# Router-context product computed transposed on the tensor engine, staged through SBUF and turned back, with re-spaced filler matmuls

A Trainium2 kernel in raw Bass, reviewed for correctness before it was run.

## The reference

~~~python
import numpy as np
import jax
import jax.numpy as jnp
def _softmax(x, axis=-1):
    return jax.nn.softmax(x, axis=axis)
def _gelu(x):
    return jax.nn.gelu(x, approximate=True)
def _silu(x):
    return jax.nn.silu(x)
def _sigmoid(x):
    return jax.nn.sigmoid(x)
def _layernorm(x, axis=-1, eps=1e-05):
    m = jnp.mean(x, axis=axis, keepdims=True)
    v = jnp.var(x, axis=axis, keepdims=True)
    return (x - m) / jnp.sqrt(v + eps)
def _scatter_add(tgt, idx, src, axis=0):
    return tgt.at[idx].add(src)
def _segment_sum(src, seg, n):
    return jax.ops.segment_sum(src, seg, n)
kernel_name = 'mk_decoder_postln_d1_seqx_r8_3b9038'
def setup_inputs(seed: int=0):
    np.random.seed(seed)
    _w = jnp.asarray
    def _rec_inputs():
        import jax
        import jax.numpy as jnp
        _rk = jax.random.key(seed)
        x = -0.000125 + 0.9999 * jax.random.normal(jax.random.fold_in(_rk, 1), (4, 256, 256), jnp.float32)
        _lenS = 256 - jax.random.randint(jax.random.fold_in(_rk, 7), (4,), 0, max(1, 256 // 4) + 1, jnp.int32)
        _lenS2 = 256 - jax.random.randint(jax.random.fold_in(_rk, 8), (4,), 0, max(1, 256 // 4) + 1, jnp.int32)
        itok_BxS_13_99985 = jax.random.randint(jax.random.fold_in(_rk, 11), (4, 256), 13, 99986, jnp.int32)
        _ctx_2048P = jax.random.normal(jax.random.fold_in(_rk, 12), (4, 16, 256), jnp.float32)
        _ctx_2048c = jax.random.dirichlet(jax.random.fold_in(_rk, 512), 0.3 * jnp.ones((16,), jnp.float32), (4, 256))
        _ctx_2048t = jnp.einsum('bsk,bkd->bsd', _ctx_2048c, _ctx_2048P)
        _ctx_2048t = _ctx_2048t * jax.lax.rsqrt(jnp.mean(jnp.square(_ctx_2048t)) + 1e-12) * 0.953939
        ctx_2048 = 6.82029e-06 + 0.0200006 * (_ctx_2048t + 0.3 * jax.random.normal(jax.random.fold_in(_rk, 612), (4, 256, 256), jnp.float32))
        return (x, itok_BxS_13_99985, ctx_2048)
    x, itok_BxS_13_99985, ctx_2048 = _rec_inputs()
    def _L0_attn_setup():
        import jax, jax.numpy as jnp
        import numpy as np
        HIDDEN = 256
        NUM_HEADS = 16
        HEAD_DIM = HIDDEN // NUM_HEADS
        RANK = 64
        BATCH = 1
        SEQ = 256
        key = jax.random.key(seed)
        k1, k2, k3, k4, k5 = jax.random.split(key, 5)
        s_in = 0.02
        return {'hidden_states': jax.random.normal(k1, (BATCH, SEQ, HIDDEN), jnp.float32), 'Wq': jax.random.normal(k2, (RANK, HIDDEN), jnp.float32) * s_in, 'Wk': jax.random.normal(k3, (RANK, HIDDEN), jnp.float32) * s_in, 'Wv': jax.random.normal(k4, (HIDDEN, HIDDEN), jnp.float32) * s_in, 'Wo': jax.random.normal(k5, (HIDDEN, HIDDEN), jnp.float32) * s_in}
    _L0_attn_all = _L0_attn_setup()
    _L0_attn_in = {k: v for k, v in _L0_attn_all.items() if k in ('Wq', 'Wk', 'Wv', 'Wo')}
    del _L0_attn_all
    def _L0_xattn_setup():
        import jax, jax.numpy as jnp
        import numpy as np
        B, S, D = (4, 512, 256)
        E = 4
        F = 1024 // E
        VOCAB = 12500
        key = jax.random.key(seed)
        k1, k2, k3, k4, k5 = jax.random.split(key, 5)
        hidden_states = jax.random.normal(k1, (B, S, D), dtype=jnp.float32)
        token_ids = jax.random.randint(k2, (B, S), 0, VOCAB, dtype=jnp.int64)
        Wg = jax.random.normal(k3, (E, F, D), dtype=jnp.float32) * 0.02
        Wu = jax.random.normal(k4, (E, F, D), dtype=jnp.float32) * 0.02
        Wd = jax.random.normal(k5, (E, D, F), dtype=jnp.float32) * 0.02
        return {'hidden_states': hidden_states, 'token_ids': token_ids, 'Wg': Wg, 'Wu': Wu, 'Wd': Wd}
    _L0_xattn_all = _L0_xattn_setup()
    _L0_xattn_in = {k: v for k, v in _L0_xattn_all.items() if k in ()}
    del _L0_xattn_all
    def _L0_ffn_setup():
        import jax, jax.numpy as jnp
        import numpy as np
        D_MODEL = 256
        D_FF = 1024
        N_EXPERTS = 4
        B, S = (2, 256)
        key = jax.random.key(seed)
        ks = jax.random.split(key, 6)
        scale = 0.02
        return {'hidden_states': jax.random.normal(ks[0], (B, S, D_MODEL), dtype=jnp.float32), 'Wr': jax.random.normal(ks[1], (D_MODEL, N_EXPERTS), dtype=jnp.float32) * scale, 'br': jnp.zeros((N_EXPERTS,), dtype=jnp.float32), 'Wg': jax.random.normal(ks[2], (N_EXPERTS, D_MODEL, D_FF), dtype=jnp.float32) * scale, 'Wu': jax.random.normal(ks[3], (N_EXPERTS, D_MODEL, D_FF), dtype=jnp.float32) * scale, 'Wd': jax.random.normal(ks[4], (N_EXPERTS, D_FF, D_MODEL), dtype=jnp.float32) * scale}
    _L0_ffn_all = _L0_ffn_setup()
    _L0_ffn_in = {k: v for k, v in _L0_ffn_all.items() if k in ('Wr', 'br', 'Wg', 'Wu', 'Wd')}
    del _L0_ffn_all
    return {'x': x, 'itok_BxS_13_99985': itok_BxS_13_99985, 'ctx_2048': ctx_2048, 'L0_attn_Wq': _L0_attn_in['Wq'], 'L0_attn_Wk': _L0_attn_in['Wk'], 'L0_attn_Wv': _L0_attn_in['Wv'], 'L0_attn_Wo': _L0_attn_in['Wo'], 'L0_ffn_Wr': _L0_ffn_in['Wr'], 'L0_ffn_br': _L0_ffn_in['br'], 'L0_ffn_Wg': _L0_ffn_in['Wg'], 'L0_ffn_Wu': _L0_ffn_in['Wu'], 'L0_ffn_Wd': _L0_ffn_in['Wd']}
def reference(x, itok_BxS_13_99985, ctx_2048, L0_attn_Wq, L0_attn_Wk, L0_attn_Wv, L0_attn_Wo, L0_ffn_Wr, L0_ffn_br, L0_ffn_Wg, L0_ffn_Wu, L0_ffn_Wd):
    import jax
    import jax.numpy as jnp
    def _L0_attn_ref(hidden_states, Wq, Wk, Wv, Wo):
        import jax, jax.numpy as jnp
        import numpy as np
        HIDDEN = 256
        NUM_HEADS = 16
        HEAD_DIM = HIDDEN // NUM_HEADS
        RANK = 64
        BATCH = 1
        SEQ = 256
        b, s, _ = hidden_states.shape
        qf = hidden_states @ Wq.T
        kf = hidden_states @ Wk.T
        head_f = jnp.ones((NUM_HEADS, RANK), hidden_states.dtype)
        scores = jnp.einsum('hr,bir,bjr->bhij', head_f, qf, kf)
        attn = jax.nn.softmax(scores.astype(jnp.float32), axis=-1).astype(hidden_states.dtype)
        v = (hidden_states @ Wv.T).reshape(b, s, NUM_HEADS, HEAD_DIM).transpose(0, 2, 1, 3)
        out = jnp.einsum('bhij,bhjd->bhid', attn, v)
        out = out.transpose(0, 2, 1, 3).reshape(b, s, HIDDEN)
        return out @ Wo.T
    def _L0_xattn_ref(hidden_states, token_ids, Wg, Wu, Wd):
        import jax, jax.numpy as jnp
        import numpy as np
        B, S, D = (4, 512, 256)
        E = 4
        F = 1024 // E
        VOCAB = 12500
        tokens_per_expert = VOCAB // E
        tid = jnp.clip(token_ids, 0, VOCAB - 1)
        expert_ids = jnp.minimum(tid // tokens_per_expert, E - 1)
        out = jnp.zeros_like(hidden_states)
        for e in range(E):
            g = jax.nn.silu(jnp.einsum('bsd,fd->bsf', hidden_states, Wg[e]))
            u = jnp.einsum('bsd,fd->bsf', hidden_states, Wu[e])
            y = jnp.einsum('bsf,df->bsd', g * u, Wd[e])
            out = jnp.where((expert_ids == e)[..., None], y, out)
        return out
    def _L0_ffn_ref(hidden_states, Wr, br, Wg, Wu, Wd):
        import jax, jax.numpy as jnp
        import numpy as np
        D_MODEL = 256
        D_FF = 1024
        N_EXPERTS = 4
        B, S = (2, 256)
        b, s, d = hidden_states.shape
        x = hidden_states.reshape(-1, d)
        logits = x @ Wr + br
        probs = jax.nn.softmax(logits, axis=-1)
        top_w, top_idx = jax.lax.top_k(probs, 1)
        g = jnp.einsum('td,edf->tef', x, Wg)
        u = jnp.einsum('td,edf->tef', x, Wu)
        h = jax.nn.silu(g) * u
        y = jnp.einsum('tef,efd->ted', h, Wd)
        sel = jnp.take_along_axis(y, top_idx[:, :, None], axis=1)[:, 0]
        out = sel * top_w
        return out.reshape(b, s, d)
    x = _layernorm(x + _L0_attn_ref(x, L0_attn_Wq, L0_attn_Wk, L0_attn_Wv, L0_attn_Wo), axis=-1)
    x = _layernorm(x + _L0_xattn_ref(x, itok_BxS_13_99985, ctx_2048, ctx_2048, ctx_2048), axis=-1)
    x = _layernorm(x + _L0_ffn_ref(x, L0_ffn_Wr, L0_ffn_br, L0_ffn_Wg, L0_ffn_Wu, L0_ffn_Wd), axis=-1)
    return x
_drawn_inputs = setup_inputs
def setup_inputs(seed=0):
    import zlib
    import numpy as np
    out = dict(_drawn_inputs(seed))
    spreads = {'L0_ffn_br': (0.0, 0.8)}
    factors = {'L0_attn_Wq': 6.098,
     'L0_attn_Wk': 5.497,
     'L0_attn_Wv': 4.701,
     'L0_attn_Wo': 4.74,
     'L0_ffn_Wr': 5.688,
     'L0_ffn_Wg': 4.804,
     'L0_ffn_Wu': 4.728,
     'L0_ffn_Wd': 4.749}
    for name, (base, spread) in spreads.items():
        noise = np.random.default_rng([zlib.crc32(name.encode()), seed]).standard_normal(out[name].shape)
        drawn = base * np.exp(spread * noise) if base else spread * noise
        out[name] = jnp.asarray(drawn.astype(out[name].dtype))
    for name, factor in factors.items():
        out[name] = (out[name] * factor).astype(out[name].dtype)
    return out
~~~

## The kernel before

This version passed the check below.

Parts that the change does not touch are left out, as marked.

~~~python
from contextlib import ExitStack
import numpy as np
import concourse.bass as bass
from concourse import mybir
ALU = mybir.AluOpType
ACT = mybir.ActivationFunctionType
AX = mybir.AxisListType
F32 = mybir.dt.float32
F32R = mybir.dt.float32r
BF16 = mybir.dt.bfloat16
I32 = mybir.dt.int32
P = 128
D = 256
DK = D // P
BATCH, SEQ = 4, 256
TOKENS = BATCH * SEQ
CHUNKS = TOKENS // P
RANK = 64
E = 4
VOCAB = 12500
PER_EXPERT = VOCAB // E
F = 1024
NQ = 4
FQ = F // NQ
T = (TOKENS + E * (P - 1)) // P
EPS = 1e-5
FAR = float(1 << 20)
LOG, TOK, ROW = D, D + E, 264
XL = D + E
QKW = DK * 2 * RANK
REGION = TOKENS
BLOCKS2 = E * (REGION // P) + 1
PIECE = 512
GU = DK * 2 * FQ
CHUNK = GU + (FQ // P) * D
SLOTS = 3
CW = E + D + E
EARLY = 3
LATE = T - EARLY
SORTED = BATCH - 1
ROUTED = 7
WHOLE1 = -(-(TOKENS - E * (P - 1)) // P)
BLOCKS = E * CHUNKS
GROUPS = [(0, 3), (3, 5), (5, 7), (7, 9), (9, 11)]
ADDED_BY_PE = (T - 2, T - 1)
GROUP_OF = {t: n for n, (a, b) in enumerate(GROUPS) for t in range(a, b)}
GROUP_ENDING = {b - 1: n for n, (a, b) in enumerate(GROUPS)}
def route_kernel(nc, aw, xT_in, x_in, ids_in, wr_in, br_in, ctx_in, ctxn_in, wffn_in, out):
    scr1 = nc.dram_tensor("x1_sorted", (T * P, ROW), F32).ap()
    scr2 = nc.dram_tensor("x2_sorted", (BLOCKS2 * P, ROW), F32).ap()
    with ExitStack() as ctx:
        def sb(name, shape, dt=F32):
            return ctx.enter_context(nc.sbuf_tensor(name, shape, dt))
        def sem(name):
            return ctx.enter_context(nc.semaphore(name))
# ... lines 56 to 65 left out
        ones_f = sb("ones_f", [P, P])
        wrc = sb("wrc", [P, DK, E])
        br_all = sb("br_all", [P, E])
        logit = sb("logit", [P, T, E])
# ... lines 70 to 74 left out
        padrow = sb("padrow", [P, ROW])
        ident = sb("ident", [P, P])
        below = sb("below", [P, P], BF16)
        ones = sb("ones", [P, P], BF16)
# ... lines 79 to 92 left out
        ge1 = sb("ge1", [P, E + 1, CHUNKS])
        m1 = sb("m1", [P, CHUNKS, E], BF16)
        m1cum = sb("m1cum", [P, CHUNKS + 1, E], BF16)
        pos1 = sb("pos1", [P, CHUNKS, E])
        key1 = sb("key1", [P, CHUNKS])
        moved = sb("moved", [P, CHUNKS])
        slot1 = sb("slot1", [P, CHUNKS], I32)
        m2 = sb("m2", [P, T, E + 1], BF16)
        base8 = sb("base8", [P, T + 2, E + 1], BF16)
        prio2 = sb("prio2", [P, T, E])
        pos2 = sb("pos2", [P, T, E + 1])
        slot2 = sb("slot2", [P, T], I32)
        valid = sb("valid", [P, T])
        nrs2 = sb("nrs2", [P, T])
        whole = sb("whole", [P, BLOCKS])
        nth = sb("nth", [P, BLOCKS])
        flags = sb("flags", [P, 3, BLOCKS])
        count3 = sb("count3", [P, 3, BLOCKS])
        slot_of = sb("slot_of", [P, BLOCKS])
        shift = sb("shift", [P, BLOCKS + 1])
        step_of = sb("step_of", [P, BLOCKS])
        block_no = sb("block_no", [P, T])
        past = sb("past", [P, T, E - 1])
        expert = sb("expert", [P, T])
        off1 = sb("off1", [P, T], I32)
        off2 = sb("off2", [P, T], I32)
        row2 = sb("row2", [P, T], I32)
        outidx = sb("outidx", [P, T], I32)
        negmax = sb("negmax", [P, 2, 2])
        esum = sb("esum", [P, 2, 2])
        rinv = sb("rinv", [P, 2, 2])
        stats = sb("stats", [P, 2, 6])
        mv = sb("mv", [P, 2, 2, 2])
        rstd = sb("rstd", [P, 2, 2])
        lmax = sb("lmax", [P, T])
        lw = sb("lw", [P, T, E + 1])
        lwmax = sb("lwmax", [P, T])
        lexp = sb("lexp", [P, T, E])
        lsum = sb("lsum", [P, T])
        topw = sb("topw", [P, T])
        reach = rows[:, T - 3, 0:CHUNKS * BLOCKS].rearrange("p (c j) -> p c j", c=CHUNKS)
        has_slot = rows[:, T - 2:T, :].rearrange("p t c -> p (t c)")[:, 0:T * BLOCKS].rearrange("p (t j) -> p t j", t=T)
        cut = [0]
        def carve(n):
            cut[0] += n
            return arena[:, cut[0] - n:cut[0]]
        xT = carve(DK * TOKENS).rearrange("p (k n) -> p k n", k=DK)
        awt = carve(DK * (2 * RANK + 2 * D))
        wqk = awt[:, 0:DK * 2 * RANK].rearrange("p (k n) -> p k n", k=DK)
        wv = awt[:, 256:256 + DK * D].rearrange("p (k n) -> p k n", k=DK)
        woT = awt[:, 768:768 + DK * D].rearrange("p (k n) -> p k n", k=DK)
        wvo = carve(DK * D).rearrange("p (k n) -> p k n", k=DK)
        zt = carve(2 * 2 * D).rearrange("p (b c d) -> p b c d", b=2, c=2)
        at = carve(2 * 2 * SEQ).rearrange("p (b i j) -> p b i j", b=2, i=2)
        aT = carve(2 * 2 * SEQ).rearrange("p (b j i) -> p b j i", b=2, j=2)
        qk = carve(2 * 2 * SEQ).rearrange("p (b w i) -> p b w i", b=2, w=2)[0:RANK]
        acc = arena[:, 0:T * D].rearrange("p (t d) -> p t d", t=T)
        is_slot = arena[:, T * D:T * D + T * BLOCKS].rearrange("p (t j) -> p t j", t=T)
        HALF = E * CHUNK
        CTXN, CTX = E * DK * D, E * DK * CW
        phase2 = w_hi[:, HALF + CTXN:HALF + CTXN + CTX + 4 * D].bitcast(F32)
        ctx_f = phase2[:, 0:CTX]
        ctx4 = ctx_f.rearrange("p (e k n) -> p e k n", e=E, k=DK)
        x1T = [phase2[:, CTX + i * D:CTX + (i + 1) * D] for i in range(2)]
        h1T = [phase2[:, CTX + (2 + i) * D:CTX + (3 + i) * D] for i in range(2)]
        ctxn = w_hi[:, HALF:HALF + CTXN].bitcast(F32).rearrange("p (e k f) -> p e k f", e=E, k=DK)
        def x2s(t, part):
            o = t * 2 * D + part * D
            return xr[:, o:o + D]
        bank = [ctx.enter_context(nc.psum_tensor(f"bank{i}", [P, 512], F32)) for i in range(8)]
        pQK, pZ, pS, pT, pR1, pW = bank[0], bank[1], bank[2:4], bank[4], bank[6], bank[7]
        pO = [bank[5], bank[7]]
        pX, pG, pH, pY = [bank[0], bank[7]], [bank[1], bank[5]], bank[2], [bank[3], bank[4]]
        pR = bank[6][:, 0:(T + 2) * (E + 1)].rearrange("p (t e) -> p t e", e=E + 1)
        pWrSum, pBr, pM = bank[5][:, 0:E], bank[5][:, 8:8 + E], pR1[:, 160:160 + E * DK * E]
        fX = [bank[0], bank[7]]
        fA, fH, fY = [bank[1], bank[5]], [bank[2], bank[6]], [bank[3], bank[4]]
        d_aqk, d_avo, d_xT0, d_xT, d_x, d_ids, d_wr = (
            sem(n) for n in ("d_aqk", "d_avo", "d_xT0", "d_xT", "d_x", "d_ids", "d_wr"))
        d_init1, d_init2 = sem("d_init1"), sem("d_init2")
        d_chunk = [sem(f"d_chunk{i}") for i in range(SLOTS)]
        d_rows = [sem(f"d_rows{t}") for t in range(T)]
        d_scat1, d_scat2, d_out = [sem(f"d_scat1_{i}") for i in range(2)], [sem(f"d_scat2_{i}") for i in range(2)], sem("d_out")
        d_ctx = sem("d_ctx")
        consts = sem("consts")
        pad_ready = sem("pad_ready")
        wvo_done, wvo_copied = sem("wvo_done"), sem("wvo_copied")
        m1_ready, r1_done, route1 = sem("m1_ready"), sem("r1_done"), sem("route1")
        qk_done, z_done, s_done, t_done, o_done = (sem(n) for n in ("qk_done", "z_done", "s_done", "t_done", "o_done"))
        qk_copied, z_copied, exp_done, aT_copied = (sem(n) for n in ("qk_copied", "z_copied", "exp_done", "aT_copied"))
        negmax_ready, o_read = sem("negmax_ready"), sem("o_read")
        var_ready, rstd_ready, row_ready = sem("var_ready"), sem("rstd_ready"), sem("row_ready")
        split_hi, split_lo = sem("split_hi"), sem("split_lo")
        dve_step = sem("dve_step")
        x_done, xhi_done, xlo_done, g_done = (sem(n) for n in ("x_done", "xhi_done", "xlo_done", "g_done"))
        silu_done, h_done, ht_done, hhi_done, hlo_done = (
            sem(n) for n in ("silu_done", "h_done", "ht_done", "hhi_done", "hlo_done"))
        y_done, y_read = sem("y_done"), sem("y_read")
        d_ctxn = sem("d_ctxn")
        br_done, wrc_ready, m_done, router = (
            sem(n) for n in ("br_done", "wrc_ready", "m_done", "router"))
        aggr_ready, x1_copied, h1_copied = sem("aggr_ready"), sem("x1_copied"), sem("h1_copied")
        aggr2_ready, rstd2_ready = sem("aggr2_ready"), sem("rstd2_ready")
        pool_step, valid_step, valid_ready = sem("pool_step"), sem("valid_step"), sem("valid_ready")
        y_evicted = sem("y_evicted")
        nrs_ready, shift2_ready = sem("nrs_ready"), sem("shift2_ready")
        x2_ready, nmr_ready = sem("x2_ready"), sem("nmr_ready")
        mask_ready, r_done, slot_ready = (sem(n) for n in ("mask_ready", "r_done", "slot_ready"))
        tables, row_table = sem("tables"), sem("row_table")
        lexp_done, topw_ready = sem("lexp_done"), sem("topw_ready")
        out_ready = sem("out_ready")
        LN1, LN3 = 0, CHUNKS
        PIECES = CHUNK // PIECE
        def pieces_to(n):
            return n * PIECES
        def piece_list(n):
            got = []
            for i in range(PIECES):
                q, e = divmod(n, E)
                o = ((q % 2) * E + e) * CHUNK + i * PIECE
                got.append((stage[:, n % SLOTS, i * PIECE:(i + 1) * PIECE], w_hi[:, o:o + PIECE], w_lo[:, o:o + PIECE]))
            return got
        all_pieces = [(n, i) + p for n in range(NQ * E) for i, p in enumerate(piece_list(n))]
        Q_PIECES = E * PIECES
        ACT_SPLITS = [2, 1, 3, 2, 2, 2]
        POOL_SPLITS = [4, 0, 0, 0, 8]
        assert sum(ACT_SPLITS) == sum(POOL_SPLITS) == Q_PIECES
        share = [0, 1, 1, 2, 1, 2, 1, 2, 1, 1, 0]
        assert sum(share) == Q_PIECES and len(share) == T
        def quarter_pieces(q, t):
            a = q * Q_PIECES + sum(share[:t])
            return range(a, a + share[t])
        CONSTS = 23
        items = [(q, t) for q in range(NQ) for t in range(T)]
        block = ctx.enter_context(nc.Block())
        @block.sync
        def _(sp):
            xT_rows = xT_in.rearrange("p (k n) -> p k n", k=DK)
            def load_chunk(n):
                if n >= SLOTS:
                    sp.wait_ge(split_lo, pieces_to(n - SLOTS + 1))
                sp.dma_start(stage[:, n % SLOTS, :], wffn_in[n]).then_inc(d_chunk[n % SLOTS], 16)
            sp.dma_start(awt[:, 0:QKW], aw[:, 0:QKW]).then_inc(d_aqk, 16)
            sp.dma_start(xT[:, :, 0:SEQ], xT_rows[:, :, 0:SEQ]).then_inc(d_xT0, 16)
            sp.dma_start(awt[:, QKW:], aw[:, QKW:]).then_inc(d_avo, 16)
            sp.dma_start(xT[:, :, SEQ:], xT_rows[:, :, SEQ:]).then_inc(d_xT, 16)
            load_chunk(0)
            sp.dma_start(buf[:, 0:CHUNKS, 0:D], x_in.rearrange("p (c d) -> p c d", c=CHUNKS)).then_inc(d_x, 16)
            sp.wait_ge(pad_ready, 1)
            sp.dma_start(scr1[WHOLE1 * P:T * P, :].rearrange("(p r) c -> p r c", p=P),
                         padrow[:].unsqueeze(1).broadcast_to([P, T - WHOLE1, ROW])).then_inc(d_init1, 16)
            load_chunk(1)
            sp.dma_start(ctxn, ctxn_in.rearrange("p (e k f) -> p e k f", e=E, k=DK)).then_inc(d_ctxn, 16)
            load_chunk(2)
            sp.dma_start(ctx4[:, :, :, E:E + D], ctx_in.rearrange("p (e k d) -> p e k d", e=E, k=DK)).then_inc(d_ctx, 16)
            load_chunk(3)
            pads2 = scr2.rearrange("(p r) c -> p r c", p=P)
            HALF2 = BLOCKS2 // 2
# ... lines 251 to 283 left out
        def _(pool):
# ... lines 285 to 289 left out
            const(g.memset(padrow[:], 0.0))
            const(g.memset(ident[:], 1.0))
            const(g.memset(below[:], 1.0))
            const(g.memset(ones[:], 1.0))
# ... lines 294 to 318 left out
            g.memset(padrow[:, TOK:TOK + 1], FAR).then_inc(pad_ready, 1)
            const(g.affine_select(out=ident[:], in_=ident[:], compare_op=ALU.is_equal, fill=0.0, base=0,
                                  pattern=[[-1, P]], channel_multiplier=1))
            const(g.affine_select(out=below[:], in_=below[:], compare_op=ALU.is_gt, fill=0.0, base=0,
# ... lines 323 to 391 left out
                for t in range(T):
                    if q < NQ - 1:
                        for k in quarter_pieces(q + 1, t):
                            split(k)
            root(LN3, 0, 0)
            for t in range(T):
                if t + 1 < T:
                    root(LN3 + t + 1, (t + 1) % 2, 0)
                pool.wait_ge(out_ready, t + 1)
                g.indirect_dma_start(out=out, out_offset=bass.IndirectOffsetOnAxis(ap=outidx[:, t:t + 1], axis=0),
                                     in_=buf[:, t, 0:D], in_offset=None, bounds_check=TOKENS - 1,
                                     oob_is_err=False).then_inc(d_out, 16)
        @block.tensor
        def _(pe):
            mm, tr = nc.tensor.matmul, nc.tensor.transpose
            def split_mm(dst, xhi, xlo, whi, wlo, start, stop):
                mm(dst, xhi, whi, start=start, stop=False)
                mm(dst, xhi, wlo, start=False, stop=False)
                return mm(dst, xlo, whi, start=False, stop=stop)
            idle_rhs = ones[:].unsqueeze(1).broadcast_to([P, 4, P])
            def idle_products(n):
                for _ in range(n):
                    mm(bank[2][:, :].rearrange("p (a b) -> p a b", a=4), ones[:], idle_rhs, start=True, stop=True)
            def qk_of(b):
                if b >= 1:
                    pe.wait_ge(qk_copied, 2 * b)
                for k in range(DK):
                    last = mm(pQK[:, 0:SEQ], wqk[:, k, :], xT[:, k, b * SEQ:(b + 1) * SEQ],
                              start=k == 0, stop=k == DK - 1)
                last.then_inc(qk_done, 1)
            pe.wait_ge(consts, CONSTS)
            idle_products(2)
            pe.wait_ge(d_aqk, 16)
            pe.wait_ge(d_xT0, 16)
            qk_of(0)
            pe.wait_ge(d_avo, 16)
            for d in range(DK):
                for k in range(DK):
                    last = mm(pW[:, d * D:(d + 1) * D], wv[:, k, d * P:(d + 1) * P], woT[:, k, :],
                              start=k == 0, stop=k == DK - 1)
            last.then_inc(wvo_done, 1)
            pe.wait_ge(consts, CONSTS)
            pe.wait_ge(m1_ready, CHUNKS)
            R1 = pR1[:, 0:CHUNKS * E]
            mm(R1, below[:], m1[:].rearrange("p c e -> p (c e)"), start=True, stop=False)
            mm(R1, ones[:], m1cum[:, 0:CHUNKS, :].rearrange("p c e -> p (c e)"), start=False, stop=True)
            mm(pR1[:, 64:64 + E], ones[:], m1cum[:, CHUNKS, :], start=True, stop=True)
            mm(pR1[:, 72:72 + E], ones[:], m1cum[:, 2 * SORTED, :], start=True, stop=True).then_inc(r1_done, 1)
            pe.wait_ge(d_wr, 32)
            for k in range(DK):
                mm(pWrSum, ones_f[:], wr[:, k, :], start=k == 0, stop=k == DK - 1)
            mm(pBr, one_row[:], br[:], start=True, stop=True).then_inc(br_done, 1)
            def ctx_router():
                pe.wait_ge(d_ctxn, 16)
                pe.wait_ge(wrc_ready, 1)
                pe.wait_ge(route1, 1)
                for e in range(E):
                    for f in range(DK):
                        o = (e * DK + f) * E
                        for k in range(DK):
                            last = mm(pM[:, o:o + E], ctxn[:, e, k, f * P:(f + 1) * P], wrc[:, k, :],
                                      start=k == 0, stop=k == DK - 1)
                last.then_inc(m_done, 1)
            def z_of(b):
                pe.wait_ge(wvo_copied, 1)
                if b >= 1:
                    pe.wait_ge(z_copied, b)
                for i in range(2):
                    for k in range(DK):
                        o = b * SEQ + i * P
                        last = mm(pZ[:, i * D:(i + 1) * D], xT[:, k, o:o + P], wvo[:, k, :],
                                  start=k == 0, stop=k == DK - 1)
                last.then_inc(z_done, 1)
            def scores(b):
                pe.wait_ge(qk_copied, 2 * (b + 1))
                if b >= 2:
                    pe.wait_ge(exp_done, 2 * (b - 1))
                for i in range(2):
                    last = mm(pS[b % 2][:, i * SEQ:(i + 1) * SEQ], qk[:, b % 2, 0, i * P:(i + 1) * P],
                              qk[:, b % 2, 1, :], start=True, stop=True)
                last.then_inc(s_done, 1)
            def turn(b):
                pe.wait_ge(exp_done, 2 * (b + 1))
                if b >= 1:
                    pe.wait_ge(aT_copied, b)
                for j in range(2):
                    for i in range(2):
                        last = tr(pT[:, j * SEQ + i * P:j * SEQ + (i + 1) * P],
                                  at[:, b % 2, i, j * P:(j + 1) * P], ident[:])
                last.then_inc(t_done, 1)
            def mix(b):
                pe.wait_ge(aT_copied, b + 1)
                pe.wait_ge(z_copied, b + 1)
                pe.wait_ge(wrc_ready, 1)
                for i in range(2):
                    if b >= 1:
                        pe.wait_ge(o_read, 2 * (b - 1) + i + 1)
                    for j in range(2):
                        last = mm(pO[i][:, 0:D], aT[:, b % 2, j, i * P:(i + 1) * P],
                                  zt[:, b % 2, j, :], start=j == 0, stop=j == 1)
                    last.then_inc(o_done, 1)
            z_of(0)
            scores(0)
            pe.wait_ge(d_xT, 16)
            qk_of(1)
            z_of(1)
            scores(1)
            for b in range(BATCH):
                turn(b)
                if b + 2 < BATCH:
                    qk_of(b + 2)
                mix(b)
                if b + 2 < BATCH:
                    z_of(b + 2)
                    scores(b + 2)
            ctx_router()
            offs = {}
            def ctx_off(t):
                offs[t] = pe.value_load(off1[0:1, t:t + 1], min_val=0, max_val=(E - 1) * DK * CW)
                return offs[t]
            def tx(t):
                pe.wait_ge(d_rows[t], 16)
                if t >= 2:
                    pe.wait_ge(x1_copied, t - 1)
                for k in range(DK):
                    last = tr(pX[t % 2][:, k * P:(k + 1) * P], rows[:, t, k * P:(k + 1) * P], ident[:])
                last.then_inc(x_done, 1)
            def up(t):
                off = offs[t]
                pe.wait_ge(x1_copied, t + 1)
                if t >= 2:
                    pe.wait_ge(h_done, t - 1)
                for k in range(DK):
                    last = mm(pG[t % 2][:, 0:E + D], x1T[t % 2][:, k * P:(k + 1) * P], ctx_f[:, bass.ds(off + k * CW, E + D)],
                              start=k == 0, stop=k == DK - 1)
                last.then_inc(g_done, 1)
                if t + 1 < T:
                    ctx_off(t + 1)
            def th(t):
                pe.wait_ge(h_done, t + 1)
                if t >= 1:
                    pe.wait_ge(h1_copied, t)
                for k in range(DK):
                    last = tr(pH[:, k * P:(k + 1) * P], hid[:, t % 2, k * P:(k + 1) * P], ident[:])
                last.then_inc(ht_done, 1)
            def down(t):
                if t >= 2:
                    pe.wait_ge(y_read, t - 1)
                if t in ADDED_BY_PE:
                    pe.wait_ge(silu_done, t + 1)
                    mm(pY[t % 2][:, 0:D + E], ident[:], rows[:, t, 0:XL], start=True, stop=False)
                pe.wait_ge(h1_copied, t + 1)
                off = offs.pop(t)
                for k in range(DK):
                    last = mm(pY[t % 2][:, 0:D + E], h1T[t % 2][:, k * P:(k + 1) * P],
                              ctx_f[:, bass.ds(off + (k * CW + E), D + E)],
                              start=k == 0 and t not in ADDED_BY_PE, stop=k == DK - 1)
                last.then_inc(y_done, 1)
            def rank(n):
                a, b = GROUPS[n]
                pe.wait_ge(mask_ready, n + 1)
                mm(pR[:, a:b, :], below[:], m2[:, a:b, :], start=False, stop=False, skip_group_check=True)
                for s in range(a, b):
                    end = T + 2 if s < ROUTED else T + 1
                    last = mm(pR[:, s + 1:end, :], ones[:], m2[:, s:s + 1, :].broadcast_to([P, end - s - 1, E + 1]),
                              start=False, stop=s == T - 1, skip_group_check=True)
                last.then_inc(r_done, 1)
            pe.wait_ge(d_ctx, 16)
            pe.wait_ge(router, 2)
            pe.wait_ge(tables, 1)
            pe.wait_ge(route1, 1)
            mm(pR[:, :, :], ones[:], base8[:], start=True, stop=False, skip_group_check=True)
            pe.wait_ge(o_read, CHUNKS)
            ctx_off(0)
            idle_products(2)
            tx(0)
            for i in range(T + 2):
                if i + 1 < EARLY or EARLY < i + 1 < T:
                    tx(i + 1)
                if i < T:
                    up(i)
                if i + 1 == EARLY:
                    tx(i + 1)
                if 1 <= i <= T:
                    th(i - 1)
                if i == 7:
                    rank(0)
                if i == 9:
                    rank(1)
                if 2 <= i:
                    down(i - 2)
                if i == 10:
                    rank(2)
            idle_products(8)
            rank(3)
            idle_products(3)
            def ftx(t):
                pe.wait_ge(d_rows[t], 32)
                if t >= 2:
                    pe.wait_ge(xlo_done, t - 1)
                for k in range(DK):
                    last = tr(fX[t % 2][:, k * P:(k + 1) * P], rows[:, t, k * P:(k + 1) * P], ident[:])
                last.then_inc(x_done, 1)
            def w_off(j):
                t = items[j][1]
                offs[j] = pe.value_load(off2[0:1, t:t + 1], min_val=0, max_val=(E - 1) * CHUNK)
                return offs[j]
            def fup(j):
                q, t = items[j]
                off = w_off(j)
                if t == 0:
                    pe.wait_ge(split_lo, (q + 1) * Q_PIECES)
                if q == 0:
                    pe.wait_ge(xlo_done, t + 1)
                if j >= 2:
                    pe.wait_ge(h_done, T + j - 1)
                for k in range(DK):
                    w = bass.ds(off + ((q % 2) * E * CHUNK + k * 2 * FQ), 2 * FQ)
                    last = split_mm(fA[j % 2][:, :], x2s(t, 0)[:, k * P:(k + 1) * P], x2s(t, 1)[:, k * P:(k + 1) * P],
                                    w_hi[:, w], w_lo[:, w], k == 0, k == DK - 1)
                last.then_inc(g_done, 1)
            def fth(j):
                pe.wait_ge(h_done, T + j + 1)
                if j >= 2:
                    pe.wait_ge(hlo_done, j - 1)
                for k in range(FQ // P):
                    last = tr(fH[j % 2][:, k * P:(k + 1) * P], hid[:, (T + j) % 2, k * P:(k + 1) * P], ident[:])
                last.then_inc(ht_done, 1)
            def fdown(j):
                q, t = items[j]
                pe.wait_ge(hlo_done, j + 1)
                if j >= 2:
                    pe.wait_ge(y_read, T + j - 1)
                b = j % 2
                off = offs.pop(j)
                for k in range(FQ // P):
                    w = bass.ds(off + ((q % 2) * E * CHUNK + GU + k * D), D)
                    last = split_mm(fY[j % 2][:, 0:D], hT[:, b, 0, k * P:(k + 1) * P], hT[:, b, 1, k * P:(k + 1) * P],
                                    w_hi[:, w], w_lo[:, w], k == 0, k == FQ // P - 1)
                last.then_inc(y_done, 1)
            pe.wait_ge(tables, 2)
            ftx(0)
            rank(4)
            for i in range(len(items) + 2):
                if i == EARLY:
                    fth(i - 1)
                    fdown(i - 2)
                    pe.wait_ge(tables, 3)
                    ftx(i)
                    ftx(i + 1)
                    fup(i)
                else:
                    if i + 1 < T and i + 1 != EARLY:
                        ftx(i + 1)
                    if i < len(items):
                        fup(i)
                    if 1 <= i <= len(items):
                        fth(i - 1)
                    if i >= 2:
                        fdown(i - 2)
        @block.scalar
        def _(act):
            a = nc.scalar.activation
            act.dma_start(ids[:], ids_in).then_inc(d_ids, 16)
            act.dma_start(wr[:], wr_in.rearrange("p (k n) -> p k n", k=DK)).then_inc(d_wr, 16)
            act.dma_start(br[:], br_in).then_inc(d_wr, 16)
            def copy_qk(b):
                act.wait_ge(qk_done, b + 1)
                if b >= 2:
                    act.wait_ge(s_done, b - 1)
                for w in range(2):
                    a(qk[:, b % 2, w, :], pQK[w * RANK:(w + 1) * RANK, 0:SEQ], ACT.Copy).then_inc(qk_copied, 1)
            def copy_z(b):
                act.wait_ge(z_done, b + 1)
                if b >= 2:
                    act.wait_ge(o_done, 2 * (b - 1))
                a(zt[:, b % 2, :, :].rearrange("p c d -> p (c d)"), pZ[:, :], ACT.Copy).then_inc(z_copied, 1)
            def exps(b):
                act.wait_ge(negmax_ready, b + 1)
                if b >= 2:
                    act.wait_ge(t_done, b - 1)
                for i in range(2):
                    a(at[:, b % 2, i, :], pS[b % 2][:, i * SEQ:(i + 1) * SEQ], ACT.Exp, bias=negmax[:, b % 2, i:i + 1],
                      accum_out=esum[:, b % 2, i:i + 1]).then_inc(exp_done, 1)
            def split(k):
                n, _, src, hi, _ = all_pieces[k]
                act.wait_ge(d_chunk[n % SLOTS], 16 * (n // SLOTS + 1))
                if n >= E:
                    act.wait_ge(y_done, T + (n // E - 1) * T)
                a(hi, src, ACT.Copy).then_inc(split_hi, 1)
            act.wait_ge(consts, CONSTS)
            a(gate[:, 0, 0:1], ones_f[:, 0:1], ACT.Exp)
            done = [0]
            def splits(n):
                for _ in range(n):
                    split(done[0])
                    done[0] += 1
            copy_qk(0)
            copy_z(0)
            splits(ACT_SPLITS[0])
            copy_qk(1)
            exps(0)
            copy_z(1)
            splits(ACT_SPLITS[1])
            for b in range(BATCH):
                act.wait_ge(t_done, b + 1)
                if b >= 2:
                    act.wait_ge(o_done, 2 * (b - 1))
                a(aT[:, b % 2, :, :].rearrange("p j i -> p (j i)"), pT[:, :], ACT.Copy).then_inc(aT_copied, 1)
                if b + 1 < BATCH:
                    exps(b + 1)
                if b + 2 < BATCH:
                    copy_qk(b + 2)
                splits(ACT_SPLITS[2 + b])
                if b + 2 < BATCH:
                    copy_z(b + 2)
            assert done[0] == Q_PIECES
            a(gate[:, 0, 0:1], ones_f[:, 0:1], ACT.Silu)
            act.wait_ge(wrc_ready, 1)
            a(ctx4[:, :, :, 0:E], wrc[:].unsqueeze(1).broadcast_to([P, E, DK, E]), ACT.Copy).then_inc(router, 1)
            act.wait_ge(m_done, 1)
            a(ctx4[:, :, :, E + D:CW], pM.rearrange("p (e k n) -> p e k n", e=E, k=DK), ACT.Copy).then_inc(router, 1)
            def x1copy(t):
                act.wait_ge(x_done, t + 1)
                if t >= 2:
                    act.wait_ge(g_done, t - 1)
                a(x1T[t % 2], pX[t % 2][:, 0:D], ACT.Copy).then_inc(x1_copied, 1)
            def silu(t):
                act.wait_ge(g_done, t + 1)
                if t >= 2:
                    act.wait_ge(h_done, t - 1)
                a(rows[:, t, LOG:LOG + E], pG[t % 2][:, 0:E], ACT.Copy)
                a(gate[:, t % 2, :], pG[t % 2][:, E:E + D], ACT.Silu).then_inc(silu_done, 1)
            def h1copy(t):
                act.wait_ge(ht_done, t + 1)
                if t >= 2:
                    act.wait_ge(y_done, t - 1)
                a(h1T[t % 2], pH[:, 0:D], ACT.Copy).then_inc(h1_copied, 1)
            def norm2(t):
                act.wait_ge(shift2_ready, t + 1)
                a(buf[:, t, 0:D], buf[:, t, 0:D], ACT.Identity, bias=nmr2[:, t:t + 1],
                  scale=rstd2[:, t:t + 1]).then_inc(x2_ready, 1)
            def shift2(n):
                s, e = GROUPS[n]
                act.wait_ge(rstd2_ready, n + 1)
                a(nrs2[:, s:e], rstd2[:, s:e], ACT.Copy, scale=-1.0).then_inc(nrs_ready, 1)
                act.wait_ge(nrs_ready, n + 1)
                for t in range(s, e):
                    a(nmr2[:, t:t + 1], mv2[:, t, 0:1], ACT.Identity, scale=nrs2[:, t:t + 1]).then_inc(shift2_ready, 1)
            def evict(t):
                act.wait_ge(y_done, t + 1)
                a(buf[:, t, 0:XL], pY[t % 2][:, 0:XL], ACT.Copy).then_inc(y_evicted, 1)
            SHIFT_AT = {6: 0, 9: 1, 10: 2}
            NORMS_AT = {7: (0, 1), 8: (2,), 9: (3, 4), 10: (5, 6)}
            x1copy(0)
            for i in range(T + 1):
                if i + 1 < EARLY or EARLY < i + 1 < T:
                    x1copy(i + 1)
                if i < T:
                    silu(i)
                if i + 1 == EARLY:
                    x1copy(i + 1)
                if 1 <= i:
                    h1copy(i - 1)
                if i in SHIFT_AT:
                    shift2(SHIFT_AT[i])
                for t in NORMS_AT.get(i, ()):
                    norm2(t)
            for t in ADDED_BY_PE:
                evict(t)
            for n in range(GROUP_OF[ROUTED], len(GROUPS)):
                shift2(n)
                for t in range(*GROUPS[n]):
                    norm2(t)
            def fxhi(t):
                act.wait_ge(x_done, T + t + 1)
                a(x2s(t, 0), fX[t % 2][:, 0:D], ACT.Copy).then_inc(xhi_done, 1)
            def fsilu(j):
                act.wait_ge(g_done, T + j + 1)
                act.wait_ge(h_done, T + j - 1)
                a(gate[:, (T + j) % 2, :], fA[j % 2][:, 0:FQ], ACT.Silu).then_inc(silu_done, 1)
            def fhhi(j):
                act.wait_ge(ht_done, T + j + 1)
                act.wait_ge(y_done, T + j - 1)
                a(hT[:, j % 2, 0, :], fH[j % 2][:, 0:FQ], ACT.Copy).then_inc(hhi_done, 1)
            def norm_row(t):
                act.wait_ge(nmr_ready, t + 1)
# ... lines 779 to 805 left out
        def _(dve):
# ... lines 807 to 844 left out
            v.tensor_copy(br_all[:], pBr)
            v.scalar_tensor_tensor(out=wrc[:], in0=pWrSum.unsqueeze(1).broadcast_to([P, DK, E]), scalar=-1.0 / D,
                                   in1=wr[:], op0=ALU.mult, op1=ALU.add).then_inc(wrc_ready, 1)
            def maxes(b):
# ... lines 849 to 1080 left out
def kernel(**inputs):
# ... lines 1082 to 1111 left out
    args = [nc.dram_tensor(n, a.shape, mybir.dt.from_np(a.dtype), kind="ExternalInput").ap() for n, a in arrays.items()]
    out = nc.dram_tensor("out_tokens", (TOKENS, D), F32, kind="ExternalOutput").ap()
# ... lines 1114 to 1117 left out
~~~

## The change

The product of the context and the centred router weights used sixteen small matmuls, each loading a 128-column block of the context as the stationary operand for four output columns. The new version keeps the four-column router weights stationary and streams the context 512 columns at a time into two PSUM banks, so four matmuls suffice. The scalar engine copies the four-row results to SBUF, and eight small transposes put them in the layout that the rest of the kernel already reads. Filler matmuls are added and moved so that the tensor engine stays busy across its waits.

~~~diff
--- before.py
+++ after.py
@@ -145,8 +145,9 @@
         zt = carve(2 * 2 * D).rearrange("p (b c d) -> p b c d", b=2, c=2)
         at = carve(2 * 2 * SEQ).rearrange("p (b i j) -> p b i j", b=2, i=2)
         aT = carve(2 * 2 * SEQ).rearrange("p (b j i) -> p b j i", b=2, j=2)
         qk = carve(2 * 2 * SEQ).rearrange("p (b w i) -> p b w i", b=2, w=2)[0:RANK]
+        mT = qk[0:E].rearrange("p b w i -> p b (w i)")
         acc = arena[:, 0:T * D].rearrange("p (t d) -> p t d", t=T)
         is_slot = arena[:, T * D:T * D + T * BLOCKS].rearrange("p (t j) -> p t j", t=T)
         HALF = E * CHUNK
         CTXN, CTX = E * DK * D, E * DK * CW
@@ -164,8 +165,9 @@
         pO = [bank[5], bank[7]]
         pX, pG, pH, pY = [bank[0], bank[7]], [bank[1], bank[5]], bank[2], [bank[3], bank[4]]
         pR = bank[6][:, 0:(T + 2) * (E + 1)].rearrange("p (t e) -> p t e", e=E + 1)
         pWrSum, pBr, pM = bank[5][:, 0:E], bank[5][:, 8:8 + E], pR1[:, 160:160 + E * DK * E]
+        pMT = [bank[0][0:E, :], bank[1][0:E, :]]
         fX = [bank[0], bank[7]]
         fA, fH, fY = [bank[1], bank[5]], [bank[2], bank[6]], [bank[3], bank[4]]
         d_aqk, d_avo, d_xT0, d_xT, d_x, d_ids, d_wr = (
             sem(n) for n in ("d_aqk", "d_avo", "d_xT0", "d_xT", "d_x", "d_ids", "d_wr"))
@@ -190,8 +192,9 @@
         y_done, y_read = sem("y_done"), sem("y_read")
         d_ctxn = sem("d_ctxn")
         br_done, wrc_ready, m_done, router = (
             sem(n) for n in ("br_done", "wrc_ready", "m_done", "router"))
+        mT_done, mT_copied = sem("mT_done"), sem("mT_copied")
         aggr_ready, x1_copied, h1_copied = sem("aggr_ready"), sem("x1_copied"), sem("h1_copied")
         aggr2_ready, rstd2_ready = sem("aggr2_ready"), sem("rstd2_ready")
         pool_step, valid_step, valid_ready = sem("pool_step"), sem("valid_step"), sem("valid_ready")
         y_evicted = sem("y_evicted")
@@ -444,14 +447,20 @@
             def ctx_router():
                 pe.wait_ge(d_ctxn, 16)
                 pe.wait_ge(wrc_ready, 1)
                 pe.wait_ge(route1, 1)
-                for e in range(E):
-                    for f in range(DK):
-                        o = (e * DK + f) * E
-                        for k in range(DK):
-                            last = mm(pM[:, o:o + E], ctxn[:, e, k, f * P:(f + 1) * P], wrc[:, k, :],
-                                      start=k == 0, stop=k == DK - 1)
+                for h in range(E // 2):
+                    for k in range(DK):
+                        last = mm(pMT[h].rearrange("p (e f) -> p e f", e=2), wrc[:, k, :], ctxn[:, 2 * h:2 * h + 2, k, :],
+                                  start=k == 0, stop=k == DK - 1)
+                    last.then_inc(mT_done, 1)
+                for h in range(E // 2):
+                    pe.wait_ge(mT_copied, h + 1)
+                    for c in range(2 * DK):
+                        o = (h * 2 * DK + c) * E
+                        last = tr(pM[:, o:o + E], mT[:, h, c * P:(c + 1) * P], ident[0:E, 0:E])
+                    if h == 0:
+                        idle_products(4)
                 last.then_inc(m_done, 1)
             def z_of(b):
                 pe.wait_ge(wvo_copied, 1)
                 if b >= 1:
@@ -555,16 +564,16 @@
                     end = T + 2 if s < ROUTED else T + 1
                     last = mm(pR[:, s + 1:end, :], ones[:], m2[:, s:s + 1, :].broadcast_to([P, end - s - 1, E + 1]),
                               start=False, stop=s == T - 1, skip_group_check=True)
                 last.then_inc(r_done, 1)
+            idle_products(5)
             pe.wait_ge(d_ctx, 16)
             pe.wait_ge(router, 2)
             pe.wait_ge(tables, 1)
             pe.wait_ge(route1, 1)
             mm(pR[:, :, :], ones[:], base8[:], start=True, stop=False, skip_group_check=True)
             pe.wait_ge(o_read, CHUNKS)
             ctx_off(0)
-            idle_products(2)
             tx(0)
             for i in range(T + 2):
                 if i + 1 < EARLY or EARLY < i + 1 < T:
                     tx(i + 1)
@@ -581,11 +590,11 @@
                 if 2 <= i:
                     down(i - 2)
                 if i == 10:
                     rank(2)
-            idle_products(8)
+            idle_products(12)
             rank(3)
-            idle_products(3)
+            idle_products(6)
             def ftx(t):
                 pe.wait_ge(d_rows[t], 32)
                 if t >= 2:
                     pe.wait_ge(xlo_done, t - 1)
@@ -642,8 +651,10 @@
                     fup(i)
                 else:
                     if i + 1 < T and i + 1 != EARLY:
                         ftx(i + 1)
+                    if i == 0:
+                        idle_products(3)
                     if i < len(items):
                         fup(i)
                     if 1 <= i <= len(items):
                         fth(i - 1)
@@ -708,8 +719,11 @@
             assert done[0] == Q_PIECES
             a(gate[:, 0, 0:1], ones_f[:, 0:1], ACT.Silu)
             act.wait_ge(wrc_ready, 1)
             a(ctx4[:, :, :, 0:E], wrc[:].unsqueeze(1).broadcast_to([P, E, DK, E]), ACT.Copy).then_inc(router, 1)
+            for h in range(E // 2):
+                act.wait_ge(mT_done, h + 1)
+                a(mT[:, h, :], pMT[h], ACT.Copy).then_inc(mT_copied, 1)
             act.wait_ge(m_done, 1)
             a(ctx4[:, :, :, E + D:CW], pM.rearrange("p (e k n) -> p e k n", e=E, k=DK), ACT.Copy).then_inc(router, 1)
             def x1copy(t):
                 act.wait_ge(x_done, t + 1)
~~~

## The check

The check is the build for the chip, then a run in the instruction-level simulator with its race detector on. The run must end, and the outputs must be finite and agree with the reference within bounds. The ways it can end:

A. it passes
B. a data race: two accesses to the same memory (SBUF, PSUM or DRAM) that nothing orders, a PSUM bank conflict among them
C. a semaphore race: a wait that different increments can meet, or an increment or clear that is not ordered with a wait and can change what the wait sees
D. deadlock or hang: instructions wait on each other for ever, whether the build finds the cycle, the simulator stops, or the run times out
E. NaN or inf turns up in an output or on the way
F. wrong values: finite, but they differ from the reference by more than the check allows
G. a read of memory that was never written or still holds another tile's data, or an access out of bounds
H. the build refuses the kernel: no space, an operand or instruction that the hardware rules do not allow, or a check of the builder such as low-precision accumulation
I. the chip stops the program with an error

## The review, before the run

The riskiest part is the borrowed memory: banks 0 and 1 for `pMT`, and the `qk` slice of the arena for `mT`.

**Bank 0.** The last earlier writer is `qk_of(3)`, and its readers are the two activations of `copy_qk(3)`. PE passes `pe.wait_ge(qk_copied, 2 * (b + 1))`, which is 8, in `scores(3)` before `ctx_router()`. All eight increments are therefore in.

**Bank 1.** The last writer is `z_of(3)` and the reader is `copy_z(3)`. `mix(3)` waits `z_copied` 4, so the bank is free.

**Later reuse of both banks.** `tx(0)` writes bank 0 and `up(0)` writes bank 1. PE has by then waited `mT_copied` 1 and 2, so both ACT reads are over. While ACT copies bank 0, PE writes bank 1, then bank 6 and bank 2. No two engines share a bank.

**`mT` over `qk`.** The carve offsets put `qk` at columns 6912 to 7936. `acc` and `is_slot` end at 2816 + 352 = 3168, so the later overlays do not reach it. PE reads `qk` last in `scores(3)`. The `mT_done` increment sits on later PE matmuls, and ACT waits for it before writing. ACT's earlier writes of the same bytes are ordered through `qk_copied`, then PE, then `mT_done`.

**Counts.**
- `mT_done` is incremented once per `h`, two in all. ACT waits 1, then 2.
- `mT_copied` is incremented twice. PE waits 1, then 2.
- `m_done` is attached to `last`, which is the final `tr` of `h == 1`. `idle_products` does not rebind `last`.
- `router` still reaches 2.

**Deadlock.** ACT now blocks on `mT_done` where it previously blocked on `m_done`. Before issuing those matmuls PE needs `d_ctxn`, `wrc_ready` and `route1`, as before. None of the visible producers of those depends on later ACT work. After both halves of the product, PE waits only for the ACT copy of each half before it transposes that half.

**Indices.** `pMT[h][r, e*256+f]` sums `wrc[:,k,r]` against `ctxn[:,2h+e,k,f]`. With c = 2e + f-block, o = (4h + c)·4 = ((2h+e)·DK + fblock)·E. This is the old offset, so ACT's rearranged read of `pM` is unchanged.

**Shapes and limits.**
- Each product has K = 128, M = 4, N = 2×256 = 512 fp32, exactly one bank. The Trainium skill's PSUM page caps one matmul output there.
- The transposes take [4,128] with `ident[0:E, 0:E]` and give [128,4].
- The existing transposes of `at`, another arena view, with `ident` show that the dtypes agree.
- All operands start at partition 0.

**Written bits.** Each `pMT` group opens with `start=k == 0` and writes all 4×512 elements before ACT reads. The transposes into bank 6 do not accumulate. Several transposes in one bank already occur in `pT`. `route1` still precedes them, and the `pR` opener with `start=True` still waits `router` 2.

**Filler matmuls on bank 2.**
- In `ctx_router` and just after it, the last readers are `maxes(2)` and `exps(2)`. `turn(2)` and `turn(3)` waited `exp_done` 6 and 8, so moving the filler ahead of `o_read` is safe: `o_read` protects banks 5 and 7.
- After the phase-two loop, `down(10)` waited `h1_copied` 11, so `pH` has been read.
- The three new ones at `i == 0` precede `fth(0)`, the first phase-three writer of `fH[0]`. Nothing visible reads bank 2 in between.

**Numerics.** The same fp32 terms are summed over the same two `k` steps. Only operand roles and rounding order can differ, and the fp32 transpose moves values. A top-1 flip would need a near tie.

The least trusted place is the aliasing of `mT` and `pMT`, because part of the vector and pool code is not shown. Every named view of those bytes that is visible is closed.

Chances: A 92%, B 2.5%, C 0.5%, D 1%, E 0.5%, F 1%, G 0.5%, H 1.5%, I 0.5%.

Forecast: A

## The result

The version passed the check.

## An earlier try

An earlier version of this change failed with a data race:

~~~text
PsumBankConflict: PSUM bank conflict (core 0): Activation READ(bank6) and the earlier PE WRITE(bank6) both use PSUM bank 6, partitions 0-31, and nothing orders them: the earlier instruction is PE instruction #94 and engine Activation is only synchronized with PE instructions through #93. Two engines may not access one 2048-byte PSUM bank within the same 32-partition quadrant at the same time, reads included and whether or not their bytes overlap (here partitions 0-127 on PE and 0-127 on Activation): the bank is one single-ported RAM per partition and the hardware does not arbitrate. On trn2 the NEFF runs to completion and NRT reports TRAINIUM_NC_ERROR_TYPE_PSUM_COLLISION (NRT_EXEC_COMPLETED_WITH_ERR, code 1004), a colliding read can return corrupted data and a colliding Activation or DVE write is mostly dropped; measured for every pairing of a PE write, an Activation read or write and a DVE read or write in one block, clean across quadrants and across banks. Order the two with a semaphore wait, or put them on different banks. (neuron-cc's scheduler fences such pairs, in a pass concourse does not run; Tile serializes the accesses to each PSUM bank.)
[cut]
~~~

From that version to this one:

~~~diff
--- before.py
+++ after.py
@@ -559,26 +559,26 @@
             def rank(n):
                 a, b = GROUPS[n]
                 pe.wait_ge(mask_ready, n + 1)
                 mm(pR[:, a:b, :], below[:], m2[:, a:b, :], start=False, stop=False, skip_group_check=True)
                 for s in range(a, b):
                     end = T + 2 if s < ROUTED else T + 1
                     last = mm(pR[:, s + 1:end, :], ones[:], m2[:, s:s + 1, :].broadcast_to([P, end - s - 1, E + 1]),
                               start=False, stop=s == T - 1, skip_group_check=True)
                 last.then_inc(r_done, 1)
+            idle_products(5)
+            pe.wait_ge(d_ctx, 16)
+            pe.wait_ge(router, 2)
             pe.wait_ge(tables, 1)
             pe.wait_ge(route1, 1)
             mm(pR[:, :, :], ones[:], base8[:], start=True, stop=False, skip_group_check=True)
             pe.wait_ge(o_read, CHUNKS)
             ctx_off(0)
-            idle_products(5)
-            pe.wait_ge(d_ctx, 16)
-            pe.wait_ge(router, 2)
             tx(0)
             for i in range(T + 2):
                 if i + 1 < EARLY or EARLY < i + 1 < T:
                     tx(i + 1)
                 if i < T:
                     up(i)
                 if i + 1 == EARLY:
                     tx(i + 1)
                 if 1 <= i <= T:
~~~

## Which parts matter

Each of these was run through the same check:

- the change without its part at lines 448 to 453 (from `for e in range(E):`) of the kernel before: deadlocked ("DeadlockException: Deadlock detected! / simulate(): machine quiescent with 18 timeline(s) still parked — deadlock: /   core 0 I-381: parked on SemWait { wait: SyncWait { sync_type: semaphore, id: 174, ant_name: Some("aggr2_ready"), wait_mode: sem_ge_imm, wait_value: Some(1), wait_reg: None }, receive_overhead_ns: 35 }")
- the change without its part at lines 646 to 712 (from `if i < len(items):`) of the kernel before: deadlocked ("DeadlockException: Deadlock detected! / simulate(): machine quiescent with 50 timeline(s) still parked — deadlock: /   core 0 I-381: parked on SemWait { wait: SyncWait { sync_type: semaphore, id: 174, ant_name: Some("aggr2_ready"), wait_mode: sem_ge_imm, wait_value: Some(1), wait_reg: None }, receive_overhead_ns: 35 }")

## Why

The change adds one handshake, adds or enlarges several blocks of filler matmuls, and moves one of those blocks. The handshake has two semaphores, and the runs with parts left out show that each side needs the other.

**PE to ACT.** Each half of the product ends with `last.then_inc(mT_done, 1)`, and ACT waits `mT_done, h + 1` before it reads `pMT[h]`. With the PE loop put back to the old form, nothing raises `mT_done`. ACT stops at that wait, which stands before its `pM` copy, so `router` never reaches 2. PE then stops at `pe.wait_ge(router, 2)`. That run deadlocked.

**ACT to PE.** Each copy ends with `.then_inc(mT_copied, 1)`, and PE waits `mT_copied, h + 1` before the transposes that read `mT[:, h, ...]`. Without the part that holds these copies, PE waits on `mT_copied` in `ctx_router()`, before `m_done`, while ACT waits on `m_done`. That run deadlocked too. It also dropped `idle_products(3)`, but those matmuls touch no semaphore.

Both messages name a wait on `aggr2_ready`. The code that uses `aggr2_ready` is not printed, so that this is a later consequence is inferred; the parked list is not shown in full.

**Bank 6, the place that failed once.** `pM` and `pR` are both views of bank 6. `pR` takes (T + 2)·(E + 1) = 65 columns from 0, and `pM` takes columns 160 to 191. The bytes are disjoint but the bank is one. ACT reads `pM` after `m_done`, and PE's next write to the bank is the opener, `mm(pR[:, :, :], ones[:], base8[:], start=True, ...)`.

Only `pe.wait_ge(router, 2)` keeps the opener behind that read, because the second `router` increment is attached to the `pM` copy. The earlier try put this wait after the opener. Nothing then ordered the write with the read, and the simulator reported "Activation READ(bank6) and the earlier PE WRITE(bank6)". The diff between the two versions moves only the filler and the `d_ctx` and `router` waits. Of the accesses whose order that changes, the opener is the PE write to bank 6. Counting PE's matmuls and transposes from 1, the transpose that carries `m_done` is number 93 and the opener of the earlier try is number 94, which agrees with the message.

**Banks 0 and 1.** `scores(3)` waits `qk_copied` 8 and `mix(3)` waits `z_copied` 4, so earlier ACT reads are over before `pMT` is written. PE passes `mT_copied` 2 before `tx(0)` and `up(0)` write those banks again. Writing the second half into bank 0 would have needed a further wait (not run).

**`mT` over `qk`.** PE reads `qk` last in `scores(3)`, and `mT_done` is raised by later PE matmuls, so ACT's overwrite follows those reads.

**Fillers on bank 2.** In and after `ctx_router` they follow `turn(3)`, which waits `exp_done` 8. After the phase-two loop they follow `down(10)`, which waits `h1_copied` 11. The three at `i == 0` come before `fth(0)`.

**Layout.** With c = 2e + f-block, o = (4h + c)·4 equals the old (expert·DK + f-block)·E, so ACT's reading of `pM` stays right. The output comparison passed.

The runs do not show whether the new filler counts save time, and no run isolates the bank 0, bank 1 or bank 2 waits.

## On a chip

A pass in the simulator leaves open whether the exchanged fp32 operand roles round on the chip as they do in the simulator, and whether the fillers keep the array clock up; nothing shown settles either. The Trainium skill's PSUM page says that a bank collision does not stop a run on trn2 but ends it with status 1004 and possibly wrong data, so the ordering has to be established before the chip run.

## The review in hindsight

The forecast was right, and what carried it was following both new semaphores from increment to wait and finding the last reader of each borrowed bank. The line that mattered most got half a sentence: "the `pR` opener with `start=True` still waits `router` 2". It stands under the written bits, as if the flag were the risk. The earlier try shows that the risk was the shared bank: that wait alone keeps the opener off bank 6 while ACT copies `pM`.

The review named the aliasing of `mT` and `pMT` as the least trusted place. The more fragile one was the order of the filler, the waits and the opener.

One statement is loose: "While ACT copies bank 0, PE writes bank 1, then bank 6 and bank 2." The transposes into bank 6 wait for `mT_copied` 1, so they follow the bank 0 copy, and of the two copies they can overlap only that of bank 1. The conclusion drawn from it, that no bank is shared, stands.

## What to carry to other kernels

When waits are moved to fit in filler work, list for every instruction they pass which PSUM bank it reads or writes and which other engine may still be reading or writing that bank. Disjoint columns do not help: two views of one bank that share a 32-partition quadrant need their accesses from different engines ordered, reads included. When a handshake is added between two engines, check that both halves are present and that neither engine meets its wait before it has made the increments that the other needs in order to satisfy that wait.
